# A change to a kernel

A Trainium2 kernel in raw Bass. Each change is traced through the code before it is run; then its result is given, and at the end why.

## The inputs

From the reference program:

~~~python
kernel_name = 'mk_flamingo_gated_d2_seqx_r8_6de8d7'
~~~

The reference program's inputs, by name, type and shape:

~~~text
x: float32 [16, 128, 256]
ctx_2048: float32 [16, 128, 256]
mask_Bx1x2048_fk1: float32 [16, 1, 256]
g_xattn: float32 [2]
g_ffn: float32 [2]
L0_xattn_time_decay: float32 [256]
L0_xattn_time_first: float32 [256]
L0_ffn_gate_w: float32 [704, 256]
L0_ffn_up_w: float32 [704, 256]
L0_ffn_down_w: float32 [256, 704]
L0_ffn_gate_s: float32 [704]
L0_ffn_up_s: float32 [704]
L0_ffn_down_s: float32 [256]
L1_xattn_Wq: float32 [128, 128]
L1_xattn_bq: float32 [128]
L1_xattn_Wk: float32 [128, 128]
L1_xattn_bk: float32 [128]
L1_xattn_Wv: float32 [128, 128]
L1_xattn_bv: float32 [128]
L1_ffn_Wg: float32 [256, 8]
L1_ffn_W1: float32 [8, 256, 352]
L1_ffn_W3: float32 [8, 256, 352]
L1_ffn_W2: float32 [8, 352, 256]
L1_ffn_sw1: float32 [256, 352]
L1_ffn_sw3: float32 [256, 352]
L1_ffn_sw2: float32 [352, 256]
~~~

## The kernel

This version passes the check below. Parts that the changes do not touch are left out, as marked.

~~~python
from contextlib import ExitStack
import concourse.bass as bass
from concourse import mybir
fp32 = mybir.dt.float32
bf16 = mybir.dt.bfloat16
u32 = mybir.dt.uint32
ALU = mybir.AluOpType
ACT = mybir.ActivationFunctionType
AX = mybir.AxisListType
P = 128
B, C = 16, 256
NG, GB = 4, 4
GT = GB * P
INTER = 704
NI = -(-INTER // P)
HEADS, HD = 16, 8
T = 256
# ... lines 18 to 22 left out
NEG = 1000000.0
# ... lines 24 to 27 left out
class Chain:
    def __init__(self, eng, sem, start=0):
        self.eng, self.sem, self.start, self.n = eng, sem, start, 0
    def do(self, ins):
        ins.then_inc(self.sem, 1)
        self.n += 1
        return self.n
    def wait(self, n=None):
        self.eng.wait_ge(self.sem, self.start + (self.n if n is None else n))
def flamingo_kernel(nc, x, ctx, mask, g_xattn, g_ffn, time_decay, time_first, gate_wT, up_wT, down_wT,
                    gate_s, up_s, down_s, wqT, bq, wkT, bk, wvT, bv, Wg, W1, W3, W2, sw1, sw3, sw2, out):
    stack_scr = nc.dram_tensor("stack_scr", [B, 2, STACK * HEADS, T], bf16).ap()
    mask_scr = nc.dram_tensor("mask_scr", [9, B, T], bf16).ap()
# ... lines 41 to 46 left out
    with ExitStack() as keep:
# ... lines 48 to 52 left out
        bank = [psum[:, i * 512:(i + 1) * 512] for i in range(8)]
# ... lines 54 to 65 left out
        wq = sb("wq", [P, P])
        wk = sb("wk", [P, P])
        wv = sb("wv", [P, P])
        bqk = sb("bqk", [P, 2])
        bvb = sb("bvb", [P, P])
        maskT = sb("maskT", [P, 2, B])
        zeros = sb("zeros", [P, 2 * (C + 1)])
        space_w = sb("space_w", [P, 4 * INTER + NI * C])
        space_a = sb("space_a", [P, 4, 2 * GT])
        gw = space_w[:, 0:2 * INTER].rearrange("p (h i) -> p h i", h=2)
        uw = space_w[:, 2 * INTER:4 * INTER].rearrange("p (h i) -> p h i", h=2)
        dw = space_w[:, 4 * INTER:].rearrange("p (i c) -> p i c", c=C)
# ... lines 78 to 102 left out
        s_alone = {e: sem(f"s_alone_{e}") for e in ("sp", "dve", "pe", "pool")}
        def alone(eng):
            eng.sem_inc(s_alone[{nc.sync: "sp", nc.vector: "dve", nc.tensor: "pe", nc.gpsimd: "pool"}[eng]], 1)
        def layer_norm_stats(ch, src, n, stats=stats, mv=mv, veps=veps):
# ... lines 107 to 120 left out
        LN_STEPS = lambda n: n + n
        def power_step(eng, n, s_var, s_rstd, nth):
            eng.wait_ge(s_var, nth)
            eng.tensor_tensor(rstd[:, 0:n], veps[:, 0:n], neghalf[:, 0:n], ALU.pow).then_inc(s_rstd, 1)
# ... lines 125 to 154 left out
        def gu_shared(pe, g, i, side, first=False):
# ... lines 156 to 163 left out
        def tanh_shared(act, g, i, first=False):
# ... lines 165 to 180 left out
        with ExitStack() as part:
# ... lines 182 to 186 left out
            def semp(name):
                return sem(name, part)
# ... lines 189 to 192 left out
            hgs = sbp("hgs", [P, NI])
            hgu = sbp("hgu", [P, NI])
            HP = sbp("HP", [P, 8, GT])
            NS = GB
            G3 = NG - 1
# ... lines 198 to 208 left out
            gs = sbw("gs", [P, NI])
            us = sbw("us", [P, NI])
# ... lines 211 to 220 left out
            mfine = sbw("mfine", [P, B * T // P])
            mtmp = sbw("mtmp", [P, 3, B * T // P])
            mparts = sbw("mparts", [P, 3, 3, B * T // P], bf16)
# ... lines 224 to 237 left out
            NUM = sbw("NUM", [P, 2, GT])
            DEN = sbw("DEN", [P, 2, GT])
            Y = sbw("Y", [P, 2, GT])
# ... lines 241 to 245 left out
            a_qk = semp("a_qk")
# ... lines 247 to 251 left out
            s_ld = semp("s_ld")
# ... lines 253 to 261 left out
            s_dv0 = semp("s_dv0")
# ... lines 263 to 265 left out
            s_mps = semp("s_mps")
            s_mask = semp("s_mask")
# ... lines 268 to 273 stand in the diff
            s_gate = semp("s_gate")
            s_xr = semp("s_xr")
# ... lines 276 to 279 left out
            s_var2 = semp("s_var2")
            s_rstd2 = semp("s_rstd2")
# ... lines 282 to 288 left out
            s_num = semp("s_num")
            s_rec = semp("s_rec")
            s_y = semp("s_y")
            s_yT = semp("s_yT")
            s_x1 = semp("s_x1")
            s_z2 = semp("s_z2")
# ... lines 295 to 297 left out
            s_th = semp("s_th")
            s_h = primed("s_h")
            s_dn = primed("s_dn")
            s_x2 = primed("s_x2")
            WB, WB2 = [bank[4], bank[5]], [bank[2], bank[3]]
            DB = [bank[6], bank[7]]
            after_wkv = []
# ... lines 305 to 307 left out
            def pe_wkv_in(pe, g, h, WB=WB):
                n = 2 * g + h
                before = 2 if n == 2 else 2 * n
# ... lines 311 to 344 left out
            def act_keys_values(act, u):
                j, side = divmod(u, 2)
                act.wait_ge(s_pr, u + 1)
                if side == 0:
                    act.activation(KR[:, 2 * j:2 * j + 2, :].rearrange("p b t -> p (b t)"), KV[0][:, :], ACT.Identity,
                                   bias=bqk[:, 1:2]).then_inc(s_keep, 1)
# ... lines 351 to 353 left out
            def act_exps(act, g, h, WB=WB):
                act.wait_ge(s_kT, 2 * g + h + 1)
                if later(g):
                    act.wait_ge(s_den, 2 * g + h - 1)
                    act.wait_ge(s_num, 2 * g + h - 1)
# ... lines 359 to 371 stand in the diff
            def dve_scans(dve, g, h):
                dve_scan_b(dve, h)
                dve_scan_a(dve, g, h)
            def dve_scan_a(dve, g, h):
                n = 2 * g + h
                flat = lambda t: t[:, h, :, :].rearrange("p b t -> p (b t)")
                dve.wait_ge(s_pab, 2 * n + 1)
                dve.tensor_tensor_scan(out=SA[:, h, :], data0=DEC[:, h, :], data1=flat(PA), initial=0.0,
                                       op0=ALU.mult, op1=ALU.add).then_inc(s_scan, 1)
# ... lines 381 to 387 stand in the diff
                pool.wait_ge(s_scan, 2 * (2 * g + h) + 2)
                pool.tensor_tensor(NUM[:, h, :], SA[:, h, :], PB[:, h, :, :].rearrange("p b t -> p (b t)"), ALU.add).then_inc(s_num, 1)
# ... lines 390 to 407 stand in the diff
                            last = pe.transpose(WB[k][:, b * C + h * P:b * C + (h + 1) * P],
                                                Y[:, h, i * P:(i + 1) * P], ident[:])
                    last.then_inc(s_yT, 1)
            def dve_x1(dve, g, WB=WB):
                for k in range(2):
                    dve.wait_ge(s_yT, 2 * g + k + 1)
                    xs = X[:, bass.ds(GB * g + 2 * k, 2), :].rearrange("p b c -> p (b c)")
# ... lines 415 to 421 stand in the diff
                    dve.wait_ge((s_x, s_xb)[g], 16)
                else:
                    dve.wait_ge(s_xr, 16 * (NG - 2))
                last = layer_norm_stats(ch, xt_tile(g), GB, stats1, mv1, veps1)
                last.then_inc(s_var1, 1)
                dve.tensor_scalar(negm1[:, :], mv1[:, :, 0], -1.0, None, ALU.mult).then_inc(s_var1, 1)
# ... lines 428 to 433 left out
            def pool_rstd1(pool, g):
                pool.wait_ge(s_var1, 2 * g + 2)
                pool.tensor_tensor(rstd1[:, :], veps1[:, :], neghalf[:, 0:GB], ALU.pow).then_inc(s_rstd1, 1)
            def pool_shift1(pool, g):
                pool.wait_ge(s_rstd1, g + 1)
                pool.tensor_tensor(shift1[:, :], negm1[:, :], rstd1[:, :], ALU.mult).then_inc(s_shift1, 1)
            def act_z1(act, g):
                act.wait_ge(s_shift1, g)
                act.wait_ge(s_kT, 2 * g)
                for i in range(GB):
                    last = act.activation(Z1[:, i, :], xt_tile(g)(i), ACT.Identity, bias=shift1[:, i:i + 1],
                                          scale=rstd1[:, i:i + 1])
                last.then_inc(s_z1, 1)
            def dve_ln2(dve, ch, g):
                dve.wait_ge(s_x1, 2 * g + 2)
                dve.wait_ge(s_z2T, 2 * g)
                alone(dve)
                layer_norm_steps(ch, xt_tile(g), lambda i: Z2[:, i, :], GB, s_var2, s_rstd2, g + 1, s_z2)
            def pe_z2T(pe, g):
                pe.wait_ge(s_h, 1 + NI * g)
                for b in range(GB):
                    pe.wait_ge(s_z2, GB * g + b + 1)
                    for h in range(2):
                        last = pe.transpose(bank[h][:, b * P:(b + 1) * P], Z2[:, b, h * P:(h + 1) * P], ident[:])
                        if b == GB - 1:
                            last.then_inc(s_z2T, 1)
# ... lines 460 to 462 left out
            def act_zt(act, g, hs=(0, 1)):
                for h in hs:
                    act.wait_ge(s_z2T, 2 * g + h + 1)
                    act.activation(ZT[:, h, :], bank[h][:, :], ACT.Copy).then_inc(s_zt, 1)
            HALF_I = INTER - (NI - 1) * P
            HALF_T = GT // 2
            def pe_gu(pe, g, i, sides=(0, 1)):
                for side in sides:
# ... lines 471 to 474 left out
                    to, w = bank[2 * (i % 2) + side], (gw, uw)[side]
# ... lines 476 to 485 left out
            def act_tanh(act, g, i):
                n = columns(i)
                act.wait_ge(s_gate, NI * g + i + 1)
                act.activation(TH[:, i % 2, n], bank[2 * (i % 2)][:, n], ACT.Tanh, scale=hgs[:, i:i + 1]).then_inc(s_th, 1)
            def dve_h1(dve, ch, g, i):
                n = columns(i)
                dve.wait_ge(s_th, NI * g + i + 1)
                ch.do(dve.scalar_tensor_tensor(out=H1[:, i % 2, n], in0=TH[:, i % 2, n], scalar=1.0,
                                               in1=bank[2 * (i % 2)][:, n], op0=ALU.add, op1=ALU.mult))
            def dve_h(dve, ch, g, i):
                n = columns(i)
                if i == 0:
                    dve.wait_ge(s_dn, 1 + 2 * g)
                dve.wait_ge(s_gu, NI * g + i + 1)
                ch.wait()
                dve.scalar_tensor_tensor(out=HP[:, i, n], in0=H1[:, i % 2, n], scalar=hgu[:, i:i + 1],
                                         in1=bank[2 * (i % 2) + 1][:, n], op0=ALU.mult,
                                         op1=ALU.mult).then_inc(s_h, 1)
            def pe_down(pe, g, j, DB, between=None):
                if j == 0:
                    pe.wait_ge(s_x2, 1 + 2 * g)
                    pe.wait_ge(s_h, 1 + NI * g + NI - 1)
                to = [DB[f][:, j * C:(j + 1) * C] for f in range(2)]
                for f in range(2):
                    t = 2 * f + j
                    for i in range(NI - 1):
                        pe.matmul(to[f], HP[:, i, t * P:(t + 1) * P], dw[:, i, :], start=(i == 0), stop=False)
                        if between and i % 2 == 0:
                            between()
                if j == 0:
                    pe.wait_ge(s_h, 1 + NI * g + NI)
                for f in range(2):
                    rows = slice(HALF_I * f, HALF_I * (f + 1))
# ... lines 519 to 524 stand in the diff
                    xs = X[:, bass.ds(GB * g + 2 * k, 2), :].rearrange("p b c -> p (b c)")
                    dve.scalar_tensor_tensor(out=xs, in0=DB[k][:, :], scalar=tg[:, 2:3], in1=xs,
                                             op0=ALU.mult, op1=ALU.add).then_inc(s_x2, 1)
# ... lines 528 to 531 left out
            def pe_proj_q(pe, g, k, to=bank[7]):
                pe.wait_ge(a_z3, GB * g + k + 1)
                pe.matmul(to[:, 0:T], wq[:], Z3[:], start=True, stop=True).then_inc(a_proj, 1)
            def dve_z3(dve, b):
                dve.wait_ge(a_rstd, b // GB + 1 if isinstance(b, int) else NG)
                if later(b):
                    dve.wait_ge(a_proj, b)
                dve.tensor_scalar(Z3[:], xb(b), mv3[:, bass.ds(b, 1), 0], rstd3[:, bass.ds(b, 1)], ALU.subtract, ALU.mult).then_inc(a_z3, 1)
# ... lines 540 to 542 left out
            def act_qk(act, b, of=bank[7]):
                act.wait_ge(a_proj, b + 1)
                if later(b):
                    act.wait_ge(a_rest, 2 * b)
                act.activation(QK[:, 0:T], of[:, 0:T], ACT.Identity, bias=bqk[:, 0:1]).then_inc(a_qk, 1)
            def act_part(act, b, r):
                if r == 0:
                    act.wait_ge(a_masked, b + 1)
                    if later(b):
                        act.wait_ge(a_scr, 16 * N_STORE * b)
                else:
                    act.wait_ge(a_rest, 2 * b + 1)
                act.activation(part_of(r), QK2, ACT.Copy).then_inc(a_part, 1)
# ... lines 556 to 561 left out
            def pool_query(pool, g, k):
                b = GB * g + k
                pool.wait_ge(a_qk, b + 1)
                pool.tensor_tensor(QK[:, 0:T], QK[:, 0:T], MB[:, k, :], ALU.mult).then_inc(a_masked, 1)
            def pool_masked(pool, g, k):
                pool_keys(pool, g, k)
                pool_query(pool, g, k)
            def pool_rest(pool, b, r):
                pool.wait_ge(a_part, 2 * b + r + 1)
                pool.tensor_tensor(QK2 if r == 0 else part_of(2), QK2, part_of(r), ALU.subtract).then_inc(a_rest, 1)
# ... lines 572 to 574 left out
            def sp_store(sp, g, k):
                b = GB * g + k
                sp.wait_ge(a_rest, 2 * b + 2)
                alone(sp)
                to = stack_scr[bass.ds(b, 1), :, 0:6 * P, :].rearrange("o q (r c) t -> (o c) q r t", c=P)
                for side, block, parts in ((0, 0, (0, 3)), (1, 0, (3, 6)), (0, 3, (0, 2)), (1, 3, (4, 6)),
                                           (0, 5, (0, 1)), (1, 5, (5, 6))):
                    lo, hi = parts
                    dst, src = to[:, side, block:block + hi - lo, :], PARTS[:, lo:hi, :]
                    sp.dma_start(dst, src).then_inc(a_scr, 16)
            def dve_stats3(dve, ch, g):
                dve.wait_ge(s_x2, 1 + 2 * (g + 1))
# ... lines 587 to 595 left out
            def dve_one_of_last(dve, ch, i):
# ... lines 597 to 601 left out
                for t in range(GB):
                    ch.do(dve.bn_aggr(mv3[:, GB * G3 + t, :], stats3[:, t, :]))
                ch.wait()
                dve.tensor_scalar(veps3[:, GB * G3:B], mv3[:, GB * G3:B, 1], EPS, None, ALU.add).then_inc(a_var, 1)
            def pool_power3(pool, g):
# ... lines 607 to 615 stand in the diff
                    for primed_sem in at_one:
                        sp.sem_inc(primed_sem, 1)
# ... lines 618 to 627 left out
                    sp.dma_start(mrow[:], mask).then_inc(s_mask, 16)
                    sp.dma_start(mfine[:], mask.rearrange("b (c t) -> (b c) t", t=B * T // P)).then_inc(s_mask, 16)
# ... lines 630 to 634 left out
                    sp.dma_start(dw[:, 0:NI - 1, :], down_wT[0:n5, :].rearrange("(i p) c -> p i c", p=P)).then_inc(s_wts, 16)
                    for f in range(2):
                        sp.dma_start(dw[HALF_I * f:HALF_I * (f + 1), NI - 1, :], down_wT[n5:INTER, :]).then_inc(s_wts, 16)
# ... lines 638 to 647 left out
                    with nc.allow_non_contiguous_dma(reason="small vectors"):
                        for dst, src in small:
                            sp.dma_start(dst, src).then_inc(s_ld, 16)
# ... lines 651 to 659 left out
                    sp.wait_ge(s_mp, 1)
                    sp.dma_start(mask_scr.rearrange("s b (c t) -> (b c) s t", t=B * T // P),
                                 mparts[:, :, :, :].rearrange("p a r t -> p (a r) t")).then_inc(s_mps, 16)
# ... lines 663 to 669 left out
                    nil = zeros[0:B, 0:T // 2].bitcast(bf16)
                    rows = [(mask_rows(0, 0, 3), same(mask_scr[0], 3)), (mask_rows(0, 3, 5), same(mask_scr[1], 2)),
# ... lines 672 to 677 left out
                    assert len(rows) == N_ROWS
                    for dst, src in rows:
# ... lines 680 to 686 stand in the diff
                    with nc.allow_non_contiguous_dma(reason="small vectors"):
                        act.dma_start(td[:], time_decay).then_inc(s_decay, 16)
                        act.dma_start(tf[:], time_first).then_inc(s_decay, 16)
                        act.dma_start(bqk[:, 1:2], bk).then_inc(s_bk, 16)
# ... lines 691 to 694 left out
                    act.wait_ge(s_dv0, 2)
# ... lines 696 to 700 left out
                    for u in range(N_UNITS):
                        act_keys_values(act, u)
                        if u == N_EXPS:
                            act_exps(act, 1, 0)
                        if u == N_TANH:
                            act.wait_ge(s_gates, 16 * N_GATES)
                            act.activation(tg[:], gates[:], ACT.Tanh).then_inc(s_act0, 1)
# ... lines 708 to 728 stand in the diff
                    act.wait_ge(s_late, 16 * 5)
                @block.gpsimd
                def _(pool):
# ... lines 732 to 738 left out
                    pool.memset(zeros[:], 0.0).then_inc(s_pool0, 1)
# ... lines 740 to 745 left out
                    pool.tensor_scalar(upos[:], tf[:], 0.0, -1.0, ALU.max, ALU.mult).then_inc(s_dv0, 1)
                    pool.tensor_scalar(uneg[:], tf[:], 0.0, None, ALU.min).then_inc(s_dv0, 1)
                    pool_rstd1(pool, 0)
                    pool_rstd1(pool, 1)
                    pool_shift1(pool, 1)
                    for h in range(2):
# ... lines 752 to 788 stand in the diff
                    pe_wkv_in(pe, 0, 0)
                    pe_wkv_in(pe, 0, 1, WB2)
                    for u in range(N_UNITS):
                        if u == N_IN:
                            pe.wait_ge(s_mask, 32)
                            for h in range(2):
# ... lines 795 to 830 stand in the diff
                    dve_stats1(dve, ch, 0)
                    dve.wait_ge(s_act0, 2)
# ... lines 833 to 837 left out
                    dve_stats1(dve, ch, 1)
                    dve_products(dve, 0, 0)
                    dve_scans(dve, 0, 0)
                    dve_products(dve, 0, 1, WB2)
# ... lines 842 to 911 stand in the diff
                    return sb(name, shape, dt, att)
                def semp(name):
                    return sem(name, att)
                QKA = sbp("QKA", [P, NS, 2, HALF, T], bf16)
# ... lines 916 to 941 left out
                a_yo = semp("a_yo")
                a_x3 = semp("a_x3")
# ... lines 944 to 950 stand in the diff
                PT = HP[:, :, :].rearrange("p (a s q) (r t) -> p a s (q r) t", a=2, s=2, r=2)
                AHEAD_S, AHEAD_V, AHEAD_Q, AHEAD_Z = 2, 3, 4, 5
                def rows_of(h):
                    lo = 64 * (h // HALF)
                    return slice(lo, lo + STACK), h % HALF
                def head_of(n):
                    return n // 2 + HALF * (n % 2)
                def score(pe, k, n, tt, to):
                    rows, h = rows_of(head_of(n))
# ... lines 960 to 965 left out
                def score_T(pe, k, q, st, m, to=None):
                    rows, h = rows_of(turned_head(q, m))
                    if to is None:
                        to = TBK3[THIRDS[turned_at(q, st, m // 2)]]
# ... lines 970 to 1009 left out
                def pe_both(pe, to_score, to_turn, p):
# ... lines 1011 to 1018 stand in the diff
                        score_T(pe, to_turn[1], i, st, 2 * half)
                        score(pe, to_score[1], n, 1, to).then_inc(a_s, 1)
                        score_T(pe, to_turn[1], i, st, 2 * half + 1).then_inc(a_st, 1)
# ... lines 1022 to 1121 left out
                def pool_np(pool, pch, b):
# ... lines 1123 to 1125 left out
                    nil = zeros[0:2 * HEADS, 0:P]
# ... lines 1127 to 1163 left out
                def first(b):
                    return isinstance(b, int) and b == 0
# ... lines 1166 to 1168 left out
                def turns(eng, slot, ch, sem_, per_batch):
# ... lines 1170 to 1173 left out
                    group = lambda g: Chain(eng, sem_, after + per_batch * GB * g) if ch else None
# ... lines 1175 to 1186 left out
                DB = [bank[0], bank[1]]
# ... lines 1188 to 1190 left out
                LAST_STATS = [2, 4, 10, 12, 18]
                with nc.Block() as block:
# ... lines 1193 to 1200 stand in the diff
                                alone(sp)
                                sp_mask(sp, 1, 0)
                        sp_max_store(sp, 0, 0)
                        sp_max_fill(sp, 0, 0)
                        sp_store(sp, 0, AHEAD_V)
# ... lines 1206 to 1223 left out
                        with sp.Fori(0, NG - 2) as g:
                            for k in range(3, 3 + GB):
                                sp_batch(*at(g, 0, k))
                        for b in range(GB * (NG - 2) + 3, B):
# ... lines 1228 to 1238 stand in the diff
                                act_part(act, 2, 1)
                            if i == 4:
                                act_qk(act, AHEAD_V)
                        act_part(act, AHEAD_V, 0)
# ... lines 1243 to 1245 left out
                        act.wait_ge(s_dn, 1 + 2 * NG)
                        def slot(_, g, k, p):
# ... lines 1248 to 1258 left out
                            if p == 7 and there(b, AHEAD_Z):
                                act_qk(act, b + AHEAD_Z)
                            if p in (2, 4) and there(b, AHEAD_Q):
                                act_part(act, b + AHEAD_Q, p // 2 - 1)
                        turns(act, slot, None, None, 0)
# ... lines 1264 to 1278 stand in the diff
                        pool_masked(pool, 0, AHEAD_V)
                        for b in range(2):
                            pool_vp(pool, pch, 0, b)
                        pool_rest(pool, AHEAD_V, 0)
                        pool_np(pool, pch, 0)
# ... lines 1284 to 1305 left out
                    def _(pe):
                        pairs = [(b, p) for b in range(2) for p in range(8)]
                        def pair():
# ... lines 1309 to 1312 left out
                            if (b, p) == (1, 0):
                                pe.wait_ge(a_qk, AHEAD_V + 1)
                                pe_mxT(pe, 0, 0)
# ... lines 1316 to 1331 stand in the diff
                        def slot(_, g, k, p):
                            b = GB * g + k
# ... lines 1334 to 1344 left out
                            if p == 0 and there(b, 1):
                                if there(b, AHEAD_Q):
                                    pe.wait_ge(a_qk, b + AHEAD_Q + 1)
# ... lines 1348 to 1364 left out
                            if isinstance(b, int) and (b, p) in SHARED:
                                if (b, p) == (B - 1, 7):
                                    pe.wait_ge(m_zt, 2 * G3)
# ... lines 1368 to 1373 left out
                    def _(dve):
                        fch = Chain(dve, s_dvech, after_wkv[0])
                        ln4 = Chain(dve, m_ln)
                        ch = Chain(dve, a_dve)
                        ln3 = Chain(dve, s_ln3, after_ln3[0])
# ... lines 1379 to 1398 stand in the diff
                            b = GB * g + k
                            if there(b, AHEAD_S):
# ... lines 1401 to 1430 left out
        with ExitStack() as part:
            def sbp(name, shape, dt=fp32):
                return sb(name, shape, dt, part)
            def semp(name):
                return sem(name, part)
# ... lines 1436 to 1504 left out
            with nc.Block() as block:
# ... lines 1506 to 1718 left out
                def _(dve):
# ... lines 1720 to 1813 left out
                    before = 1 + ch.n
# ... lines 1815 to 1832 left out
def kernel(**inputs):
# ... lines 1834 to 1854 left out
    for name, v in laid.items():
        arrays[f"in_{name}"] = _np.ascontiguousarray(v)
        args.append(nc.dram_tensor(f"in_{name}", v.shape, _mybir.dt.from_np(v.dtype), kind="ExternalInput").ap())
    args.append(nc.dram_tensor("out_x", (B, P, C), fp32, kind="ExternalOutput").ap())
# ... lines 1859 to 1861 left out
~~~

## The check

Each version is built for the chip and then run in the instruction-level simulator with its race detector on. The run must end, and the outputs must be finite and agree with the reference within bounds. A version can fail by a data race, a semaphore race, a deadlock, NaN or inf, wrong values, a read of memory that it has not written, or a refusal by the build. The simulator fills memory that was never written with NaN and refuses most reads of bytes that still belong to an earlier tile.

## Change 1, to the kernel above

~~~diff
--- before.py
+++ after.py
@@ -268,6 +268,7 @@
             s_mp = semp("s_mp")
             s_mst = semp("s_mst")
             s_dvech = semp("s_dvech")
+            s_poolch = semp("s_poolch")
             s_var1 = semp("s_var1")
             s_rstd1 = semp("s_rstd1")
             s_shift1 = semp("s_shift1")
@@ -359,13 +360,18 @@
                 kT = WB[0][:, :].rearrange("p (b t) -> p b t", b=GB)
                 act.activation(EB[:, h, :, 1:P], kT[:, :, 1:P], ACT.Exp, bias=uneg[:, h:h + 1]).then_inc(s_exp, 1)
                 act.activation(EA[:, h, :, 1:P], kT[:, :, 0:P - 1], ACT.Exp, bias=upos[:, h:h + 1]).then_inc(s_exp, 1)
-            def dve_products(dve, g, h, WB=WB):
+            def dve_product_a(dve, g, h, WB=WB):
                 n = 2 * g + h
                 vT = WB[1][:, :].rearrange("p (b t) -> p b t", b=GB)
                 dve.wait_ge(s_vT, 1 + n + 1)
                 dve.wait_ge(s_exp, 2 * n + 2)
                 dve.tensor_tensor(PA[:, h, :, 1:P], EA[:, h, :, 1:P], vT[:, :, 0:P - 1], ALU.mult).then_inc(s_pab, 1)
+            def dve_product_b(dve, g, h, WB=WB):
+                vT = WB[1][:, :].rearrange("p (b t) -> p b t", b=GB)
                 dve.tensor_tensor(PB[:, h, :, :], EB[:, h, :, :], vT, ALU.mult).then_inc(s_pab, 1)
+            def dve_products(dve, g, h, WB=WB):
+                dve_product_a(dve, g, h, WB)
+                dve_product_b(dve, g, h, WB)
             def dve_scan_b(dve, h):
                 dve.tensor_tensor_scan(out=SB[:, h, :], data0=DEC[:, h, :], data1=EA[:, h, :, :].rearrange("p b t -> p (b t)"),
                                        initial=0.0, op0=ALU.mult, op1=ALU.add).then_inc(s_scan, 1)
@@ -381,7 +387,7 @@
             def pool_den(pool, g, h):
                 n = 2 * g + h
                 if later(g):
-                    pool.wait_ge(s_y, n - 1)
+                    pool.wait_ge(s_y, 3 * g - 2 + 2 * h)
                 pool.wait_ge(s_scan, 2 * n + 1)
                 pool.tensor_tensor(DEN[:, h, :], SB[:, h, :], EB[:, h, :, :].rearrange("p b t -> p (b t)"), ALU.add).then_inc(s_den, 1)
             def pool_num(pool, g, h):
@@ -390,18 +396,21 @@
             def pool_sums(pool, g, h):
                 pool_den(pool, g, h)
                 pool_num(pool, g, h)
-            def dve_recip(dve, g, h):
+            def span_of(h, k):
+                return slice(0, GT) if h == 0 else slice(GT // 2 * k, GT // 2 * (k + 1))
+            def dve_recip(dve, g, h, k=0):
+                x = span_of(h, k)
                 dve.wait_ge(s_den, 2 * g + h + 1)
-                dve.reciprocal(DEN[:, h, :], DEN[:, h, :]).then_inc(s_rec, 1)
-            def pool_quot(pool, g, h):
-                n = 2 * g + h
-                pool.wait_ge(s_rec, n + 1)
-                pool.wait_ge(s_num, n + 1)
+                dve.reciprocal(DEN[:, h, x], DEN[:, h, x]).then_inc(s_rec, 1)
+            def pool_quot(pool, g, h, k=0):
+                x = span_of(h, k)
+                pool.wait_ge(s_rec, 3 * g + 1 + h + k)
+                pool.wait_ge(s_num, 2 * g + h + 1)
                 pool.wait_ge(s_yT, 2 * g)
-                pool.tensor_tensor(Y[:, h, :], NUM[:, h, :], DEN[:, h, :], ALU.mult).then_inc(s_y, 1)
-            def pe_wkv_out(pe, g, WB=WB):
-                pe.wait_ge(s_y, 2 * g + 2)
-                for k in range(2):
+                pool.tensor_tensor(Y[:, h, x], NUM[:, h, x], DEN[:, h, x], ALU.mult).then_inc(s_y, 1)
+            def pe_wkv_out(pe, g, WB=WB, ks=(0, 1)):
+                for k in ks:
+                    pe.wait_ge(s_y, 3 * g + 2 + k)
                     for b in range(2):
                         for h in range(2):
                             i = 2 * k + b
@@ -415,7 +424,6 @@
                     dve.scalar_tensor_tensor(out=xs, in0=WB[k][:, :], scalar=tg[:, 0:1], in1=xs,
                                              op0=ALU.mult, op1=ALU.add).then_inc(s_x1, 1)
             CH1 = 2 * GB + LN_STEPS(GB) + NI
-            CH1_LAST = LN_STEPS(GB) + NI
             xt_tile = lambda g: (lambda i: X[:, bass.ds(GB * g + i, 1), :].rearrange("p b c -> p (b c)"))
             def dve_stats1(dve, ch, g):
                 if isinstance(g, int) and g < 2:
@@ -519,6 +527,21 @@
                     last = pe.matmul(to[f], HP[rows, NI - 1, j * P:(j + 1) * P], dw[rows, NI - 1, :], start=False, stop=True)
                     if j == 1:
                         last.then_inc(s_dn, 1)
+            def pe_down_by_tiles(pe, g, DB, between):
+                pe.wait_ge(s_x2, 1 + 2 * g)
+                for f in range(2):
+                    rows = slice(HALF_I * f, HALF_I * (f + 1))
+                    for j in range(2):
+                        t = 2 * f + j
+                        to = DB[f][:, j * C:(j + 1) * C]
+                        for i in range(NI - 1):
+                            if f == 0 and j == 0 and i in (0, NI - 2):
+                                pe.wait_ge(s_h, 1 + NI * g + NI - 1 if i == 0 else 1 + NI * g + NI)
+                            pe.matmul(to, HP[:, i, t * P:(t + 1) * P], dw[:, i, :], start=(i == 0), stop=False)
+                            if i % 2 == 0:
+                                between()
+                        last = pe.matmul(to, HP[rows, NI - 1, j * P:(j + 1) * P], dw[rows, NI - 1, :], start=False, stop=True)
+                    last.then_inc(s_dn, 1)
             def dve_x2(dve, g, DB, ks=(0, 1)):
                 for k in ks:
                     dve.wait_ge(s_dn, 1 + 2 * g + k + 1)
@@ -607,9 +630,10 @@
                 pool.wait_ge(a_var, g + 1)
                 pool.tensor_tensor(rstd3[:, GB * g:GB * (g + 1)], veps3[:, GB * g:GB * (g + 1)], neghalf[:, 0:GB],
                                    ALU.pow).then_inc(a_rstd, 1)
-            QB = [bank[4], bank[5]]
+            QB = bank[5]
+            DBW = DB
             N_GATES, N_SMALL, N_ROWS = 2, 9, 14
-            N_UNITS, N_IN, N_EXPS, N_TANH, N_FIRST = B, 2, 5, 9, 12
+            N_UNITS, N_IN, N_EXPS, N_TANH, N_FIRST = B, 2, 5, 8, 10
             with nc.Block() as block:
                 @block.sync
                 def _(sp):
@@ -680,7 +704,6 @@
                         sp.dma_start(dst, src).then_inc(s_mst, 16)
                     for k in range(GB):
                         sp_mask(sp, 0, k)
-                    sp_store(sp, 0, 0)
                     sp.wait_ge(s_mst, 16 * N_ROWS)
                 @block.scalar
                 def _(act):
@@ -708,21 +731,15 @@
                     act_zt(act, 0, (0,))
                     act.wait_ge(s_dv0, 3)
                     def act_group(g, last):
-                        for i in range(NI):
+                        for i in range(NI - 1):
                             act_tanh(act, g, i)
                             if i == 0:
                                 act_exps(act, g + 1, 1)
-                            if i == 3 and not last:
-                                act_z1(act, g + 2)
                         if not last:
+                            act_z1(act, g + 2)
+                            act_tanh(act, g, NI - 1)
                             act_exps(act, g + 2, 0)
-                        else:
-                            act_qk(act, 0, QB[0])
-                            act_part(act, 0, 0)
-                            act_part(act, 0, 1)
-                        act_zt(act, g + 1)
-                        if last:
-                            act_qk(act, 1, QB[1])
+                            act_zt(act, g + 1)
                     with act.Fori(0, NG - 2) as g:
                         act_group(g, False)
                     act_group(NG - 2, True)
@@ -752,37 +769,50 @@
                         pool_den(pool, 0, h)
                     for h in range(2):
                         pool_num(pool, 0, h)
-                    for h in range(2):
-                        pool_quot(pool, 0, h)
+                    pool_quot(pool, 0, 0)
+                    for k in range(2):
+                        pool_quot(pool, 0, 1, k)
+                    pch = Chain(pool, s_poolch)
+                    pool.wait_ge(s_ld, 16 * N_SMALL)
+                    pch.do(pool.tensor_scalar(hgs[:], gs[:], 0.5, None, ALU.mult))
+                    pch.wait()
+                    pool.tensor_tensor(hgu[:], hgs[:], us[:], ALU.mult).then_inc(s_dv0, 1)
+                    power_step(pool, GB, s_var2, s_rstd2, 1)
+                    pool.wait_ge(s_z2, GB)
+                    pool_sums(pool, 1, 0)
                     pool.wait_ge(s_wts, 96)
                     pool.tensor_tensor(dw[:, :, :], dw[:, :, :], dsb[:, :].unsqueeze(1).broadcast_to([P, NI, C]),
                                        ALU.mult).then_inc(s_dw, 1)
-                    power_step(pool, GB, s_var2, s_rstd2, 1)
-                    pool.wait_ge(s_z2, GB)
-                    pool_sums(pool, 1, 0)
-                    def pool_group(g, last):
+                    def pool_mask_parts():
+                        n = B * T // P
+                        nil = zeros[:, 0:3 * n].rearrange("p (a t) -> p a t", a=3)
+                        pool.wait_ge(s_mask, 32)
+                        for j, (mul, add) in enumerate(((-NEG, 0.0), (NEG, -NEG), (-1.0, 1.0))):
+                            pch.do(pool.tensor_scalar(mtmp[:, j, :], mfine[:], mul, add, ALU.mult, ALU.add))
+                        for r in range(3):
+                            pch.wait()
+                            last = pool.tensor_tensor(mparts[:, :, r, :], mtmp[:, :, :], nil, ALU.add)
+                            if r == 2:
+                                last.then_inc(s_mp, 1)
+                                break
+                            pch.do(last)
+                            pch.wait()
+                            pch.do(pool.tensor_tensor(mtmp[:, :, :], mtmp[:, :, :], mparts[:, :, r, :], ALU.subtract))
+                    for g in range(NG - 1):
                         pool_quot(pool, g + 1, 0)
                         pool_sums(pool, g + 1, 1)
-                        if not last:
-                            pool_rstd1(pool, g + 2)
-                            pool_shift1(pool, g + 2)
-                        else:
+                        for k in range(2):
+                            pool_quot(pool, g + 1, 1, k)
+                        if g == NG - 2:
                             pool_power3(pool, 0)
-                        pool_quot(pool, g + 1, 1)
-                        if last:
                             pool_keys(pool, 0, 0)
+                            break
+                        pool_rstd1(pool, g + 2)
+                        pool_shift1(pool, g + 2)
+                        if g == 0:
+                            pool_mask_parts()
                         power_step(pool, GB, s_var2, s_rstd2, g + 2)
-                        if not last:
-                            pool_sums(pool, g + 2, 0)
-                            return
-                        pool_query(pool, 0, 0)
-                        for r in range(2):
-                            pool_rest(pool, 0, r)
-                        pool_masked(pool, 0, 1)
-                        pool_power3(pool, 1)
-                    with pool.Fori(0, NG - 2) as g:
-                        pool_group(g, False)
-                    pool_group(NG - 2, True)
+                        pool_sums(pool, g + 2, 0)
                 @block.tensor
                 def _(pe):
                     pe.wait_ge(s_id, 1)
@@ -795,36 +825,28 @@
                                 last = pe.transpose(bank[0][:, h * B:(h + 1) * B], mrow[:, h * P:(h + 1) * P], ident[0:B, 0:B])
                             last.then_inc(s_mT, 1)
                             pe_wkv_in(pe, 1, 0)
-                        if u == N_FIRST:
-                            pe_wkv_out(pe, 0, WB2)
+                        if u in (N_FIRST, N_FIRST + 2):
+                            pe_wkv_out(pe, 0, WB2, ((u - N_FIRST) // 2,))
                         pe_keys_values(pe, u)
                     pe.wait_ge(s_mT2, 1)
                     pe_z2T(pe, 0)
                     pe.wait_ge(s_wts, 96)
-                    def pe_group(g, last):
-                        for i in range(NI):
+                    for g in range(NG - 1):
+                        for i in range(NI - 1):
                             pe_gu(pe, g, i)
                             if i == 0:
                                 pe_wkv_in(pe, g + 1, 1)
-                            if i == NI - 2:
-                                pe_wkv_out(pe, g + 1)
+                        pe_wkv_out(pe, g + 1)
+                        if g == NG - 2:
+                            pe.wait_ge(s_x2, 1 + 2 * g)
+                            pe_proj_q(pe, 0, 0)
+                            break
+                        pe_gu(pe, g, NI - 1)
                         pe.wait_ge(s_dw, 1)
-                        if last:
-                            pe.wait_ge(s_x1, 2 * NG)
-                            pe_proj_q(pe, 0, 0, QB[0])
                         pe_down(pe, g, 0, DB)
-                        if not last:
-                            pe_wkv_in(pe, g + 2, 0)
+                        pe_wkv_in(pe, g + 2, 0)
                         pe_z2T(pe, g + 1)
-                        if last:
-                            pe_proj_q(pe, 0, 1, QB[1])
                         pe_down(pe, g, 1, DB)
-                        if last:
-                            pe_gu(pe, G3, 0)
-                            pe.wait_ge(s_x2, 1 + 2 * G3)
-                            pe_proj_q(pe, 0, 2)
-                    for g in range(NG - 1):
-                        pe_group(g, g == NG - 2)
                 @block.vector
                 def _(dve):
                     ch = Chain(dve, s_dvech)
@@ -842,70 +864,56 @@
                     dve_scans(dve, 0, 1)
                     dve.wait_ge(s_mT, 1)
                     dve.tensor_copy(maskT[:, :, :].rearrange("p h b -> p (h b)"), bank[0][:, 0:2 * B]).then_inc(s_mT2, 1)
-                    for h in range(2):
-                        dve_recip(dve, 0, h)
-                    dve_products(dve, 1, 0)
-                    dve_scan_b(dve, 0)
+                    dve_recip(dve, 0, 0)
+                    for k in range(2):
+                        dve_recip(dve, 0, 1, k)
+                    dve_product_a(dve, 1, 0)
                     dve.wait_ge(s_act0, 3)
                     dve_x1(dve, 0, WB2)
                     dve_ln2(dve, ch, 0)
+                    dve_product_b(dve, 1, 0)
                     dve_zt(dve, 0, 1)
-                    dve_scan_a(dve, 1, 0)
-                    dve.wait_ge(s_ld, 16 * N_SMALL)
-                    ch.do(dve.tensor_scalar(hgs[:], gs[:], 0.5, None, ALU.mult))
-                    ch.wait()
-                    dve.tensor_tensor(hgu[:], hgs[:], us[:], ALU.mult).then_inc(s_dv0, 1)
-                    ch.do(dve.tensor_scalar(wq[:], wq[:], HD ** -0.5, None, ALU.mult))
-                    ch.do(dve.tensor_scalar(bqk[:, 0:1], bqk[:, 0:1], HD ** -0.5, None, ALU.mult))
-                    dve.wait_ge(s_mask, 32)
-                    for j, (mul, add) in enumerate(((-NEG, 0.0), (NEG, -NEG), (-1.0, 1.0))):
-                        ch.do(dve.tensor_scalar(mtmp[:, j, :], mfine[:], mul, add, ALU.mult, ALU.add))
-                    for r in range(3):
-                        ch.wait()
-                        last = dve.tensor_copy(mparts[:, :, r, :], mtmp[:, :, :])
-                        if r == 2:
-                            last.then_inc(s_mp, 1)
-                            break
-                        ch.do(last)
-                        ch.wait()
-                        ch.do(dve.tensor_tensor(mtmp[:, :, :], mtmp[:, :, :], mparts[:, :, r, :], ALU.subtract))
+                    dve_scans(dve, 1, 0)
+                    dve.wait_ge(s_dv0, 3)
                     before = ch.n
                     ln3 = Chain(dve, s_ln3)
                     def dve_group(ch, g, last):
                         dve_recip(dve, g + 1, 0)
-                        for i in range(NI):
+                        for i in range(NI - 1):
                             dve_h1(dve, ch, g, i)
                             dve_h(dve, ch, g, i)
                             if i == 0:
                                 dve_products(dve, g + 1, 1)
-                                dve_scans(dve, g + 1, 1)
-                            if i == 1 and not last:
-                                dve_stats1(dve, ch, g + 2)
-                            if i == 1 and last:
-                                dve_stats3(dve, ln3, 0)
+                                dve_scan_b(dve, 1)
+                            if i == 1:
+                                dve_scan_a(dve, g + 1, 1)
+                                dve_recip(dve, g + 1, 1, 0)
+                            if i == 2:
+                                dve_recip(dve, g + 1, 1, 1)
+                                if last:
+                                    dve_stats3(dve, ln3, 0)
+                                else:
+                                    dve_stats1(dve, ch, g + 2)
                             if i == 3 and last:
+                                dve.tensor_scalar(wq[:], wq[:], HD ** -0.5, None, ALU.mult)
+                                dve.tensor_scalar(bqk[:, 0:1], bqk[:, 0:1], HD ** -0.5, None, ALU.mult)
                                 dve_z3(dve, 0)
-                            if i == 2:
-                                dve_recip(dve, g + 1, 1)
-                            if i == 4:
-                                dve_x1(dve, g + 1)
+                        if last:
+                            return
+                        dve_x1(dve, g + 1)
+                        dve_h1(dve, ch, g, NI - 1)
+                        dve_h(dve, ch, g, NI - 1)
                         dve_ln2(dve, ch, g + 1)
-                        if not last:
-                            dve_products(dve, g + 2, 0)
-                            dve_scans(dve, g + 2, 0)
-                        else:
-                            dve_z3(dve, 1)
-                            dve_stats3(dve, ln3, 1)
-                            dve_z3(dve, 2)
+                        dve_products(dve, g + 2, 0)
+                        dve_scans(dve, g + 2, 0)
                         dve_x2(dve, g, DB)
-                        assert ch.n == (CH1_LAST if last else CH1)
+                        assert ch.n == CH1
                     with dve.Fori(0, NG - 2) as g:
                         dve_group(Chain(dve, s_dvech, before + CH1 * g), g, False)
-                    before += CH1 * (NG - 2)
-                    dve_group(Chain(dve, s_dvech, before), NG - 2, True)
-                    after_wkv.append(before + CH1_LAST)
+                    ch = Chain(dve, s_dvech, before + CH1 * (NG - 2))
+                    dve_group(ch, NG - 2, True)
+                    after_wkv.append(ch.start + ch.n)
                     after_ln3.append(ln3.n)
-                    dve.wait_ge(s_x2, 1 + 2 * (NG - 1))
             wkv.close()
             with ExitStack() as att:
                 def sbp(name, shape, dt=fp32):
@@ -944,7 +952,7 @@
                 a_mg = semp("a_mg")
                 SBK = [bank[0], bank[1]]
                 THIRDS = [n % 3 for n in range(HEADS - 1)] + [1]
-                SBK3, TBK3 = bank[0:3], bank[3:6]
+                SBK3, TBK3 = [bank[2], bank[0], bank[1]], bank[3:6]
                 def last_use(n):
                     return max(m for m in range(-HEADS, n) if THIRDS[m % HEADS] == THIRDS[n])
                 PVB, MISC = bank[6], bank[7]
@@ -1011,8 +1019,8 @@
                     i, st = p // 2, p % 2
                     for n, half in ((2 * p, 1), (2 * p + 1, 0)):
                         to = SBK3[THIRDS[n]]
-                        if first(GB * to_turn[0] + to_turn[1]) and p == 0:
-                            pe.wait_ge(s_x2, 1 + 2 * G3 + n + 1)
+                        if first(GB * to_turn[0] + to_turn[1]) and n in (1, 2):
+                            pe.wait_ge(s_x2, 1 + 2 * G3 + n)
                         score_bank(pe, *to_score, n)
                         score(pe, to_score[1], n, 0, to)
                         turned_bank(pe, *to_turn, i, st, half)
@@ -1193,8 +1201,7 @@
                     @block.sync
                     def _(sp):
                         for b in range(AHEAD_V):
-                            if b > 0:
-                                sp_store(sp, 0, b)
+                            sp_store(sp, 0, b)
                             sp_fill(sp, 0, b)
                             if b == 0:
                                 sp.wait_ge(a_masked, 1)
@@ -1228,11 +1235,17 @@
                             sp_batch(*divmod(b, GB))
                     @block.scalar
                     def _(act):
+                        act_qk(act, 0)
+                        act_tanh(act, NG - 2, NI - 1)
+                        act_part(act, 0, 0)
+                        act_part(act, 0, 1)
+                        act_zt(act, G3)
+                        act_qk(act, 1, QB)
+                        act_part(act, 1, 0)
+                        act_part(act, 1, 1)
                         for i in range(NI):
                             act_tanh(act, G3, i)
-                            if i < 2:
-                                act_part(act, 1, i)
-                            if i == 2:
+                            if i == 0:
                                 act_qk(act, 2)
                             if i == 3:
                                 act_part(act, 2, 0)
@@ -1264,15 +1277,21 @@
                     @block.gpsimd
                     def _(pool):
                         pch = Chain(pool, a_pool)
+                        pool_query(pool, 0, 0)
+                        pool_rest(pool, 0, 0)
+                        power_step(pool, GB, s_var2, s_rstd2, NG)
+                        pool_rest(pool, 0, 1)
+                        pool_masked(pool, 0, 1)
+                        pool_power3(pool, 1)
                         for r in range(2):
                             pool_rest(pool, 1, r)
-                        pool_masked(pool, 0, 2)
                         pch.do(pool.memset(VP[:, :, :, :, :], 0.0))
                         pch.wait()
                         for i in range(2):
                             pch.do(pool.memset(VP[:, :, :, :, 2 * HD * i + HD]
                                                .rearrange("p s a (h i) -> p (s a) h i", i=2)[:, :, :, i], 1.0))
                         pch.wait()
+                        pool_masked(pool, 0, 2)
                         pool_power3(pool, 2)
                         for r in range(2):
                             pool_rest(pool, 2, r)
@@ -1316,16 +1335,29 @@
                             if (b, p) == (1, 4):
                                 pe.wait_ge(a_nm, 1)
                                 pe_proj_q(pe, 1, 0)
+                        pe_gu(pe, NG - 2, NI - 1)
+                        pe.wait_ge(a_qk, 1)
+                        pe_down(pe, NG - 2, 0, DBW)
+                        parts = [None, None, None, lambda: pe_z2T(pe, G3), None, None]
+                        def turn_z2():
+                            part = parts.pop(0)
+                            if part:
+                                part()
+                        pe_down(pe, NG - 2, 1, DBW, turn_z2)
+                        pe.wait_ge(s_x1, 2 * NG)
+                        pe_proj_q(pe, 0, 1, QB)
+                        pe_gu(pe, G3, 0)
+                        pe.wait_ge(s_x2, 1 + 2 * G3)
+                        pe_proj_q(pe, 0, 2)
+                        pe.wait_ge(a_qk, 2)
                         for i in range(1, NI):
                             for side in range(2):
                                 pe_gu(pe, G3, i, (side,))
-                                if i > 1:
-                                    pair()
+                                pair()
                             if i == 3:
                                 pe.wait_ge(a_qk, AHEAD_V)
                                 pe_proj_q(pe, 0, AHEAD_V)
-                        for j in range(2):
-                            pe_down(pe, G3, j, DB, pair)
+                        pe_down_by_tiles(pe, G3, DB, pair)
                         while pairs:
                             pair()
                         pe.wait_ge(a_red, 2 * HEADS)
@@ -1379,20 +1411,28 @@
                         def reduces(b, lo, hi):
                             for h in range(lo, hi):
                                 dve_reduce(dve, 0, b, h, PRO)
+                        dve_x1(dve, G3)
+                        dve_h1(dve, fch, NG - 2, NI - 1)
+                        dve_h(dve, fch, NG - 2, NI - 1)
+                        dve_ln2(dve, fch, G3)
+                        dve_z3(dve, 1)
+                        dve_stats3(dve, ln3, 1)
+                        dve_z3(dve, 2)
+                        dve_x2(dve, NG - 2, DBW)
                         for i in range(NI):
-                            if i > 1:
-                                reduces(0, 4 * (i - 2), 4 * (i - 2) + 2)
+                            if i > 0:
+                                reduces((i - 1) // 4, 4 * ((i - 1) % 4), 4 * ((i - 1) % 4) + 2)
                             dve_h1(dve, fch, G3, i)
                             dve_h(dve, fch, G3, i)
-                            if i > 1:
-                                reduces(0, 4 * (i - 2) + 2, 4 * (i - 2) + 4)
+                            if i > 0:
+                                reduces((i - 1) // 4, 4 * ((i - 1) % 4) + 2, 4 * ((i - 1) % 4) + 4)
                             if i == 0:
                                 dve_z3(dve, AHEAD_V)
                                 dve.tensor_scalar(maskG[:, :, :], maskT[:, :, :], tg[:, 1:2], None, ALU.mult).then_inc(a_mg, 1)
                             if i == 1:
                                 dve_stats3(dve, ln3, 2)
                         dve_z3(dve, AHEAD_Q)
-                        reduces(1, 0, 16)
+                        reduces(1, 4, 16)
                         dve_x2(dve, G3, DB)
                         dve.wait_ge(a_mg, 1)
                         def slot(ch, g, k, p):
~~~

### Trace

1. The diff, in order.
 - Semaphore `s_poolch` is added.
 - `dve_products` splits into halves a and b.
 - The `pool_den` wait becomes `3 * g - 2 + 2 * h`.
 - Reciprocal and quotient of h=1 run in two column halves. `pe_wkv_out` waits per k.
 - `CH1_LAST` goes. `pe_down_by_tiles` appears.
 - `QB` is bank 5, `DBW` is banks 6 and 7, `N_TANH` is 8, `N_FIRST` is 10.
 - `sp_store(0,0)`, and on each engine the tail of group 2 (i=5, x1(3), ln2(3), down(2), x2(2), zt(3), proj_q 1 and 2), move into the second block.
 - Pool takes over hgs, hgu and the mask parts, and its loop is unrolled.
 - `SBK3` becomes banks 2, 0, 1, and its first-use waits become n in (1, 2).
 - Pairs and reduces start one chunk earlier.

2. Do the new counts agree? `s_rec` and `s_y` rise by 3 per group. `pool_quot` waits `3 * g + 1 + h + k`: g=0 gives 1, 2, 3; g=1 gives 4, 5, 6; g=3 gives 10, 11, 12. `pool_den` for (1,0) waits s_y 1, which is quot(0,0), the last reader of DEN h=0. For (1,1) it waits 3. For (3,1) it waits 9. `pe_wkv_out` waits `3 * g + 2 + k`: for k=0 that is 2, covering quot(0,0) and columns 0:256 of h=1, exactly tiles i=0,1. For k=1 it is 3. Counts agree.

3. Product b has no wait of its own. It always follows product a on DVE, whose `s_exp` and `s_vT` waits cover it. The PE overwrite of banks 4 and 5 for n=3 waits on `2 * n` = 6 (if the unseen line waits on s_pab), and product b(1,0) is the sixth increment. It now follows ln2(0), which needs pool's power_step(1). Pool reaches that after quot(0,*) and hgu, neither of which needs b(1,0). `pool_sums(1,0)` waits s_scan 5 only afterwards. No cycle.

4. hgs and hgu on Pool: `pool.wait_ge(s_ld, 16 * N_SMALL)`, then `pch.do`, `pch.wait`, then inc of s_dv0 to 3. Act and DVE wait s_dv0 3. DVE scales wq and bqk without its own s_ld wait, but s_dv0 3 follows pool's s_ld wait, so the loads are ordered. The scaled wq reaches PE through a_z3, incremented by a later DVE instruction. The Trainium skill's PSUM page calls the VectorE queue strict FIFO, and z3's completion is what increments. Closed.

5. Mask parts on Pool: n = 16*256/128 = 32, so `zeros[:, 0:96]` lies inside 514 columns and is memset earlier on Pool. Operands are SBUF only, and each dependent step has `pch.wait()`. `s_mp` rises once, with r=2. This now runs after pool_rstd1(2), which needs stats1(2) and thus s_xr. Could SP load those x rows after its `s_mp` wait? The lines issuing s_xr are left out, so that stays open. Nothing printed shows such an order.

6. First-block group g=0.
 - PE: gu 0..4, wkv_in(1,1) at i=0, wkv_out(1), gu 5, down j0, wkv_in(2,0), z2T(1), down j1.
 - Act: tanh 0, exps(1,1), tanh 1..4, z1(2), tanh 5, exps(2,0), zt(1).
 - DVE: i=0 products and scan_b; i=1 scan_a and recip half 0; i=2 recip half 1 and stats1(2).
 - Pool: quot(1,0), sums(1,1), quot halves, rstd1, shift1, mask, power_step(2), sums(2,0).
 Act's z1(2) waits shift1(2), which depends on DVE i=2 and, of the tanhs, on tanh 0..2 only. DVE x1(1) needs wkv_out(1), which PE issues before gu 5. h(0,5) needs tanh 5, which act issues after z1(2). ln2(1) needs power_step(2). exps(2,0) needs wkv_in(2,0), which follows down j0's wait for h(0,5). All drain. The chain set per group is unchanged (stats1, six h1, ln2), so CH1 holds.

7. Block boundary. The last DVE group returns after h(2,4), and `after_wkv` is `ch.start + ch.n`, so fch continues exactly. Nothing waits for x2(2) any more at the end. The Y transposes of wkv_out(3) precede reuse of the wkv bytes: the first fill needs a_rest 2. That follows power_step(4), which follows ln2(3), which follows x1(3) waiting s_yT 8. Ordered even without a barrier. Z2 is now written after `wkv.close()`. Its allocation is left out, so whether it belongs to wkv cannot be read. TH, H1 and ZT were already used in the second block.

8. Second block, PSUM.
 - proj_q(0,0) into bank 7 waits s_x2 5, so x2(1) has read it.
 - `pe.wait_ge(a_qk, 1)` precedes down(2) into banks 6 and 7.
 - `DBW` keeps those banks although `DB` is rebound to banks 0 and 1.
 - `turn_z2` is called 3 times per f, six in all, for six entries. The fourth does z2T(3) into banks 0 and 1 after s_h 19, while accumulation sits in bank 7. Different banks.
 - proj_q(0,1) into bank 5 waits s_x1 8, after x1(3) has read bank 5.
 - proj_q(0,2) into bank 7 waits s_x2 7.
 - Pairs start after a_qk 2, so bank 5 has been read.

9. Second block, cycle test. Pool: query(0) needs a_qk 1. rest(0,0) needs act part(0,0), which follows tanh(2,5), fed by PE's first gu. power_step(4) needs ln2(3), which needs h(2,5). Act zt(3) needs z2T(3), needing z2. qk(1) needs a_proj 2 and a_rest 2. DVE z3(2) needs a_proj 2, which PE issues after down(2,1) once z3(1) is done. x2(2) follows. Act part(1,0) waits for sp_store(0,0), now first on SP, needing a_rest 2. Every edge points backward.

10. Pairs and reduces. At i=1 PE issues gu side 0, pair 0, side 1, pair 1; DVE reduces heads 0,1, then h1, h, then heads 2,3. Pair 0 needs the batch 0 fill, independent of group 3's later work. At i=5 pair 8 waits a_qk 4. Act issues qk(3) after tanh(3,4) with a_proj 4 (PE, i=3) and a_rest 6; rest(2) follows power3(2), needing stats3(2) from DVE i=1. mxT needs batch 0 reduces, which end at DVE i=4. Reduces cover b=0 in i=1..4, b=1 heads 0..4 in i=5, then 4..16: all 32. Pair 12 waits a_nm during down, after the s_h 25 wait has passed. No cycle seen; the banks of `PRO` are left out.

11. `pe_down_by_tiles`: each of four groups finishes before the next starts, so a start that clears a bank's bits, as the Trainium skill's PSUM page describes, loses nothing. i=0 waits s_h 24, i=4 waits 25, before the last slab. s_dn rises per f, matching x2's k.

12. SBK3: score 1 goes to bank 0 after s_x2 8, score 2 to bank 1 after s_x2 9, matching DB[0] and DB[1]. Score 0 goes to bank 2, last used by gu(3,5) and read by h1 and h, covered by s_h 25. Closed.

13. Weighing: no fault is shown on printed lines. The riskiest new access is ln2(3) and z2T(3) on Z2 after the wkv scope closes, which no printed line settles; next is the s_xr order on SP. The riskiest visible access, down(2) over bank 7, closes at `pe.wait_ge(a_qk, 1)`. The forecast is a pass, with doubt left for those unseen lines.

Verdict before the run: it passes the check (chance of passing: 73 in 100).

### Result

The version passed the check.

## Why change 1 passed

A near version failed with a data race:

~~~text
RaceCondition: Single-core race (core 0)
READ(space_a) without proper synchronization with prior op WRITE(space_a) which is DVE instruction #190, but this READ is only synchronized with DVE instructions through #187.
Prior Instruction I-5501 : DVE TensorScalarPtr wait:S[s_th]>=18 out=[dt.float32@space_a_set+3584:[[4096, 128], [1, 256]]] in=[dt.float32@space_a_set+2560:[[4096, 128], [1, 256]], 1, dt.float32@psum_set+1024:[[4096, 128], [1, 256]]] op0=AluOpType.add reverse0=False op1=AluOpType.mult reverse1=False apply_transpose=False is_tensor_scalar_addr=False is_scalar_tensor_tensor=True is_tensor_tensor_scan=False negate_second_output=False  update:S[s_dvech]++1
[cut]
~~~

From that version to this one:

~~~diff
--- before.py
+++ after.py
@@ -913,5 +913,5 @@
                     ch = Chain(dve, s_dvech, before + CH1 * (NG - 2))
                     dve_group(ch, NG - 2, True)
-                    after_wkv.append(ch.n)
+                    after_wkv.append(ch.start + ch.n)
                     after_ln3.append(ln3.n)
             wkv.close()
~~~

The riskiest join is the DVE chain crossing into the second block. `dve_group(ch, NG - 2, True)` now returns after h(2,4), so h1(2,5) and h(2,5) run on `fch = Chain(dve, s_dvech, after_wkv[0])`. `s_dvech` is not reset between them, and `Chain.wait` waits for `start + n`.

`ch.start` is `before + CH1 * (NG - 2)`, with CH1 = 8 + 8 + 6 = 22, so `before + 44`. The last group adds five h1 increments (stats3 uses `ln3`). Hence `after_wkv.append(ch.start + ch.n)` gives `before + 49`, and h(2,5) waits for `before + 50`, exactly the increment of h1(2,5).

The near version appended `ch.n`, 5, so that wait asked only for 6, long since met. The message's prior write carries `s_th>=18` (6*2 + 5 + 1), so it is h1(2,5), in1 at psum +1024, bank 2. The unprinted READ is likely the `in0=H1` operand of the following `dve_h`.

The deciding rule, from the message and the Trainium skill's Vector engine page: program order on DVE does not make a read after write safe; where a wait on the chain's semaphore is to order it, that wait must reach the producer's count.

The trace in hindsight. The forecast was right. Step 7 decided it: `after_wkv` is `ch.start + ch.n`, so `fch` continues exactly; step 6's unchanged CH1 supports it, though neither recounts to `before + 50`.

One detail of step 12 is false: bank 2 of gu(3,5) is read by `act_tanh` and `dve_h1`, while `dve_h` reads bank 3 and H1. Its conclusion stands, since h(3,5), which raises s_h to 25, waits for h1(3,5), which waits for the tanh. The recounts of s_rec, s_y, s_h, s_x2 and the 32 reduces agree with the code.

Steps 3, 5, 7 and 10 rested partly on left-out lines: the s_pab wait, the s_xr loads, Z2's allocation, the banks of `PRO`. The simulator pass settles these doubts for the check only; on a chip they are not run.

To carry over. When a change carries a semaphore chain across a block boundary in mid-group, check that the successor starts from the semaphore's absolute count (start plus own increments), and recompute the first wait against its producer's increment.
